# A change to a kernel

A Trainium2 kernel in raw Bass. Each change is traced through the code before it is run; then its result is given, and at the end why.

## The inputs

From the reference program:

~~~python
kernel_name = 'mk_conv_preact_d2_conv_nchw256_r2_5adcac'
_drawn_inputs = setup_inputs
def setup_inputs(seed: int=0):
    np.random.seed(seed)
    _w = jnp.asarray
    def _rec_inputs():
        import jax
        import jax.numpy as jnp
        _gk = jax.random.key(seed)
        x = -0.0003929 + 0.9999 * jax.random.normal(jax.random.fold_in(_gk, 1), (16, 128, 32, 32), jnp.float32)
        return x
    x = _rec_inputs()
    def _L0_conv_setup():
        import jax, jax.numpy as jnp
        import numpy as np
        from jax import lax
        BN_EPS = 1e-05
        key = jax.random.key(seed)
        ks = jax.random.split(key, 4)
        B, C1, H, W = (16, 128, 32, 32)
        E, C2, K = (4, 128, 3)
        x = jax.random.normal(ks[0], (B, C1, H, W), dtype=jnp.float32)
        w_route = jax.random.normal(ks[1], (E, C1), dtype=jnp.float32) * 0.02
        b_route = jnp.zeros((E,), dtype=jnp.float32)
        w_experts = jax.random.normal(ks[2], (E, C2, C1, K, K), dtype=jnp.float32) * 0.02
        bn_gamma = jnp.ones((C2,), dtype=jnp.float32)
        bn_beta = jnp.zeros((C2,), dtype=jnp.float32)
        bn_mean = jnp.zeros((C2,), dtype=jnp.float32)
        bn_var = jnp.ones((C2,), dtype=jnp.float32)
        return {'x': x, 'w_route': w_route, 'b_route': b_route, 'w_experts': w_experts, 'bn_gamma': bn_gamma, 'bn_beta': bn_beta, 'bn_mean': bn_mean, 'bn_var': bn_var}
    _L0_conv_all = _L0_conv_setup()
    _L0_conv_in = {k: v for k, v in _L0_conv_all.items() if k in ('w_route', 'b_route', 'w_experts', 'bn_gamma', 'bn_beta', 'bn_mean', 'bn_var')}
    del _L0_conv_all
    def _L1_conv_setup():
        import jax, jax.numpy as jnp
        import numpy as np
        key = jax.random.key(seed)
        kx, kw = jax.random.split(key)
        x = jax.random.normal(kx, (32, 128, 56, 56), dtype=jnp.float32)
        W = jax.random.normal(kw, (128, 128, 3, 3), dtype=jnp.float32)
        return {'x': x, 'W': W}
    _L1_conv_all = _L1_conv_setup()
    _L1_conv_in = {k: v for k, v in _L1_conv_all.items() if k in ('W',)}
    del _L1_conv_all
    return {'x': x, 'L0_conv_w_route': _L0_conv_in['w_route'], 'L0_conv_b_route': _L0_conv_in['b_route'], 'L0_conv_w_experts': _L0_conv_in['w_experts'], 'L0_conv_bn_gamma': _L0_conv_in['bn_gamma'], 'L0_conv_bn_beta': _L0_conv_in['bn_beta'], 'L0_conv_bn_mean': _L0_conv_in['bn_mean'], 'L0_conv_bn_var': _L0_conv_in['bn_var'], 'L1_conv_W': _L1_conv_in['W']}
def setup_inputs(seed=0):
    import zlib
    import numpy as np
    out = dict(_drawn_inputs(seed))
    spreads = {'L0_conv_b_route': (0.0, 0.381),
     'L0_conv_bn_gamma': (1.0, 0.2),
     'L0_conv_bn_beta': (0.0, 0.1),
     'L0_conv_bn_mean': (0.0, 0.1),
     'L0_conv_bn_var': (1.0, 0.2)}
    factors = {'L0_conv_w_route': 52.774}
    for name, (base, spread) in spreads.items():
        noise = np.random.default_rng([zlib.crc32(name.encode()), seed]).standard_normal(out[name].shape)
        drawn = base * np.exp(spread * noise) if base else spread * noise
        out[name] = jnp.asarray(drawn.astype(out[name].dtype))
    for name, factor in factors.items():
        out[name] = (out[name] * factor).astype(out[name].dtype)
    return out
~~~

## The kernel

This version passes the check below. Parts that the changes do not touch are left out, as marked.

~~~python
from contextlib import ExitStack
import numpy as np
import concourse.bass as bass
from concourse import mybir
F32 = mybir.dt.float32
F16 = mybir.dt.float16
I32 = mybir.dt.int32
ALU = mybir.AluOpType
ACT = mybir.ActivationFunctionType
B, C, H, W = 16, 128, 32, 32
E, K = 4, 3
HW = H * W
GSIZE = 4
PH = H + 2
KCO = K * C
BANK = 512
GN_EPS = 1e-5
BN_EPS = 1e-5
ACT_SCALE = 256.0
TILES, TROWS = H // 4, 4
POINTS = 6
M1, M2, P1, P2, P0, PINF = range(POINTS)
INVERSE_SCALE = -1.0 / 6.0
K_ZERO, K_INF = -1.5, -6.0
P1_SUM = 6.0
G0, G2, G1 = 0, 1, 2
KX_ORDER = (1, 0, 2)
KX_PLACE = {kx: n for n, kx in enumerate(KX_ORDER)}
DIRECT_PARTS = ((G1, 0, 1), (G1, 1, 3), (G0, 0, 3), (G2, 0, 3))
SLOT_ROW = {G0: 0, G1: 1, G2: 2}
TAP_ORDER = (4, 3, 5, 1, 0, 2, 7, 6, 8)
MID, IN = 0, 1
LAG = 3
CHAINS = B + LAG
LATE = 1
LAST_TILES = 6
LAST_ROWS = LAST_TILES * TROWS
LAST_REST = H - LAST_ROWS + 1
LAST_SCALE = 64.0
RING = 3
SCALED_FROM = 3
QUARTERS = 4
WARM = (40, 8, 15, 26)
FIRST_MIX = tuple((p, x) for p in range(4) for x in (1, 2, 3))
P_GAMMA, P_BETA, P_MEAN, P_VAR, P_WROUTE, P_BROUTE, P_COLS = 0, 1, 2, 3, 4, 8, 12
def build(nc, x, w_experts, w_sign, params, out):
# ... lines 47 to 50 left out
    with ExitStack() as ctx:
        def sb(name, shape, dt=F32):
            return ctx.enter_context(nc.sbuf_tensor(name, shape, dt))
        def psum(name, shape):
            return ctx.enter_context(nc.psum_tensor(name, shape, F32))
        def sem(name):
            return ctx.enter_context(nc.semaphore(name))
        X = sb("X", [C, B, PH, W])
        we = sb("we", [C, K, K, E, C])
        U = [sb(f"U{p}", [C, K, KCO]) for p in range(RING)]
        UM = [sb(f"UM{p}", [C, 4, KCO]) for p in range(2)]
# ... lines 62 to 65 left out
        V = [sb(f"V{p}", [C, TILES, POINTS, W]) for p in range(2)]
# ... lines 67 to 139 left out
        ps = psum("ps", [C, BANK])
# ... lines 141 to 165 left out
        less_ready = sem("less_ready")
        dev_ready = sem("dev_ready")
        dev2_ready = sem("dev2_ready")
        spread_ready = sem("spread_ready")
# ... lines 170 to 175 left out
        pooled_ready = sem("pooled_ready")
        logits_ready = sem("logits_ready")
# ... lines 178 to 189 left out
        xn_ready = sem("xn_ready")
        centre_ready = sem("centre_ready")
        pads_ready = sem("pads_ready")
        xn_top_ready = sem("xn_top_ready")
# ... lines 194 to 225 left out
        h_ready = sem("h_ready")
        hi_ready = sem("hi_ready")
        hn_ready = sem("hn_ready")
        lo_ready = sem("lo_ready")
# ... lines 230 to 235 left out
        ND = 1
        DVE_RESIDUAL = (0, B - 1)
        def img(i):
            return X[:, i, 1:1 + H, :].rearrange("p h w -> p (h w)")
        def quarter(q):
            n = HW // QUARTERS
            return img(0)[:, q * n:(q + 1) * n]
        def flat(ap):
            return ap.rearrange("p a b -> p (a b)")
        def flat3(ap):
            return ap.rearrange("p t k w -> p (t k w)")
        def wait(eng, s, n):
            if n > 0:
                eng.wait_ge(s, n)
        def rank(t):
            return max(t - ND, 0)
        def mixes_before(t):
            return len(DIRECT_PARTS) * (E - 1) * min(t, ND) + sum(E - first_mix(i) for i in range(ND, t))
        def first_mix(i):
            return 2 if i >= SCALED_FROM else 1
        def firsts_before(t):
            return len(DIRECT_PARTS) * min(t, ND) + rank(t)
        def kernel_part(u, part):
            slot, a, b = DIRECT_PARTS[part]
            return u[:, slot, a * C:b * C].rearrange("p (k n) -> p k n", k=b - a)
        def expert_part(e, part):
            slot, a, b = DIRECT_PARTS[part]
            return we[:, slot, a:b, e, :]
        def expert(e):
            return we[:].rearrange("p g k e n -> p (g k) e n")[:, :, e, :]
        def nine(u):
            return u[:].rearrange("p g (k n) -> p (g k) n", k=K)
        def tap_weights(row, kx):
            return row[:, KX_PLACE[kx] * C:(KX_PLACE[kx] + 1) * C]
        def direct_bank(i):
            return (pc, pd)[i + 2 - ND]
        def cols(c):
            return (IN if c < LAG else MID), (2 if c < B else 1)
        def small_bank(c):
            return pc[:, c - 1, :] if c in (1, 2) else ps[:]
        def in_one(c):
            return LAG <= c < CHAINS - 1
        def nm(c, k):
            return stats[:, c, k:k + 1]
        def spread(c, k):
            return stats[:, c, 3 - k:4 - k]
        def gstats(c, a, b, step=1):
            return small_bank(c)[:, 256 + 4 * c + a:256 + 4 * c + b:step]
        def gnm(c, k):
            return gstats(c, k, k + 1)
        def gvar(c, k):
            return gstats(c, 3 - k, 4 - k)
        def by_shuffles(c):
            return LAG < c < CHAINS - 1
        def group_means(c, a, b):
            return (gsum[:, c, a:b], 1.0 / GSIZE) if by_shuffles(c) else (gstats(c, a, b), 1.0)
        def gnm_chain(c):
            return c + 1 if c < LAG else LAG + 1
        def logits(c):
            return flat3(pa[:])[:, 0:E] if c == 0 else small_bank(c)[:, 128 + E * c:128 + E * (c + 1)]
        def dma_added_before(i):
            return sum(1 for j in range(i % 2, i, 2) if j not in DVE_RESIDUAL)
        def h_before(i):
            return sum(2 if j == 0 else 1 for j in DVE_RESIDUAL if j < i)
        def wait_h(eng, i):
            if i in (0, B - 1):
                eng.wait_ge(h_ready, h_before(i) + 2)
            elif i in DVE_RESIDUAL:
                eng.wait_ge(h_ready, h_before(i) + 1)
            else:
                eng.wait_ge(added[i % 2], 16 * (dma_added_before(i) + 1))
        def silus(i):
            return i + 2 + (i == B - 1)
        def his(i):
            return i + 2
        def plane(part, i):
            return part[i % 2][:, 0:HW].rearrange("p (h w) -> p h w", w=W)
        def last_points(part):
            n = LAST_TILES * POINTS * W
            return part[(B - 1) % 2][:, 0:n].rearrange("p (t k w) -> p t k w", k=POINTS, w=W)
        def last_rest(part):
            n = LAST_TILES * POINTS * W
            return part[(B - 1) % 2][:, n:n + LAST_REST * W].rearrange("p (h w) -> p h w", w=W)
        def columns_to(c):
            return sum(cols(k)[1] - cols(k)[0] for k in range(1, c + 1))
        def mixed_to(part, x):
            return FIRST_MIX.index((part, x)) + 1
        def reach(k, first, last, size):
            return max(first, 1 - k), min(last, size + 1 - k)
        block = ctx.enter_context(nc.Block())
        @block.sync
        def _(sp):
            def load(i):
                sp.dma_start(img(i), x_v[i, :, :]).then_inc(x_loaded[i], 16)
            def load_part(part):
                slot, a, b = DIRECT_PARTS[part]
                sp.dma_start(we[:, slot, a:b, :, :], w_experts[:, SLOT_ROW[slot], a:b, :, :]) \
                  .then_inc(we_loaded[part], 16)
            for q in (0, 2):
                sp.dma_start(quarter(q), x_quarters[0, q, :, :]).then_inc(x_quarter_loaded[q], 16)
            sp.dma_start(prm[:], params).then_inc(prm_loaded, 16)
            load_part(0)
            load(1)
            load_part(1)
            load_part(2)
            load_part(3)
            load(2)
            load(3)
            sp.dma_start(ws_raw[:], ws_v).then_inc(ws_loaded, 16)
            for i in range(4, B):
                sp.wait_ge(x_loaded[i - 3], 16)
                load(i)
            for i in range(B - LATE):
                wait_h(sp, i)
                sp.dma_start(out_v[i, :, :], img(i)).then_inc(h_stored[i], 16)
            sp.wait_ge(out_ready, 2)
            sp.dma_start(out_v[B - 1, :, 0:LAST_ROWS * W], img(B - 1)[:, 0:LAST_ROWS * W]).then_inc(stored, 16)
            sp.wait_ge(stored, 32)
            for p in range(2):
                sp.wait_ge(out_added[p], 16 * ((B - LATE + 1 - p) // 2))
        @block.gpsimd
        def _(pool):
# ... lines 358 to 365 left out
            def residual(i):
                pool.wait_ge(silu_ready, silus(i))
                g.dma_start(img(i), flat3(y[i % 2][:]), accum_op=ALU.add).then_inc(added[i % 2], 16)
            def add_scaled(i):
                pool.wait_ge(mix_first, firsts_before(i) + 1)
                pool.wait_ge(scaled_ready, i - SCALED_FROM + 1)
                g.dma_start(flat(U[i % RING][:]), scaled[:], accum_op=ALU.add).then_inc(scaled_added, 16)
# ... lines 373 to 397 left out
                    add_output(t - 2)
                if ND <= t < B and t not in DVE_RESIDUAL:
                    residual(t)
                if t + LAG - 1 < B:
                    add_scaled(t + LAG - 1)
        @block.tensor
        def _(pe):
            mm_ = nc.tensor.matmul
            def warm(products):
                for n in range(products):
                    mm_(pd[:, 0, 0:C], ones16[:], ones16[:], start=True, stop=True)
            def first_group_mean():
                pe.wait_ge(agg_ready, 1)
                mm_(gnm(0, IN), gneg[:], agg[0][:, 0:1], start=True, stop=True).then_inc(gnm_ready, 1)
            def wait_bank(c):
                if c > 2:
                    wait(pe, nbias_mid_ready, c - LAG)
                    pe.wait_ge(nbias_in_ready, 1)
                    pe.wait_ge(centre_ready, 2 * (min(c, B) - 1))
                    pe.wait_ge(dev_ready, min(c, B) - 1)
                    pe.wait_ge(th_ready, min(c, B))
            def group_mean(c):
                k = cols(c)[0]
                if k == IN:
                    pe.wait_ge(nm_in_ready, c + 1)
                else:
                    pe.wait_ge(nm_mid_ready, c - LAG + 1)
                wait_bank(c)
                mm_(gnm(c, k), gmat[:], nm(c, k), start=True, stop=True).then_inc(gnm_ready, 1)
            def group_var(c):
                k = cols(c)[0]
                if c == 0:
                    pe.wait_ge(first_spread_ready, 1)
                else:
                    pe.wait_ge(spread_ready, columns_to(c))
                    if c < LAG:
                        pe.wait_ge(centre_ready, 2 * c)
                data = first_spread_col[:] if c == 0 else spread(c, k)
                mm_(gvar(c, k), gmat[:], data, start=True, stop=True).then_inc(gvar_ready, 1)
            def group_stats(c):
                pe.wait_ge(nm_in_ready, c + 1)
                pe.wait_ge(nm_mid_ready, c - LAG + 1)
                pe.wait_ge(spread_ready, columns_to(c))
                wait_bank(c)
                mm_(gstats(c, 0, 4), gmat[:], stats[:, c, 0:4], start=True, stop=True).then_inc(gvar_ready, 1)
            def route_logits(i):
                pe.wait_ge(pooled_ready, i + 1)
                if i > LAG:
                    pe.wait_ge(th_ready, i)
                mm_(logits(i), ones[:], pooled[:, i, :], start=True, stop=True).then_inc(logits_ready, 1)
            def direct_part(i, part, half, some=slice(None)):
                slot, a, b = DIRECT_PARTS[part]
                taps = KX_ORDER[a:b]
                ky = SLOT_ROW[slot]
                last = part == len(DIRECT_PARTS) - 1
                if half == 0:
                    pe.wait_ge(xn_top_ready, 1)
                else:
                    pe.wait_ge(xn_ready, 1)
                pe.wait_ge(mixed, mixed_to(part, E - 1))
                r0, r1 = reach(ky, half * (H // 2), (half + 1) * (H // 2), H)
                rows = direct_bank(i)[:, half, :].rearrange("p (h w) -> p h w", w=W)
                for kx in taps[some]:
                    c0, c1 = reach(kx, 0, W, W)
                    mm = mm_(rows[:, r0 - half * (H // 2):r1 - half * (H // 2), c0:c1],
                             tap_weights(U[i % RING][:, slot, :], kx),
                             xn[:, r0 + ky:r1 + ky, c0 + kx - 1:c1 + kx - 1],
                             start=(part == 0), stop=(last and kx == taps[-1]))
                if last and kx == taps[-1]:
                    mm.then_inc(direct_ready, 1)
            def point(t, bank, j, k, weights, taps=KX_ORDER):
                for kx in taps:
                    c0, c1 = reach(kx, 0, W, W)
                    mm = mm_(bank[:, :, j, c0:c1], tap_weights(weights, kx),
                             V[t % 2][:, :, k, c0 + kx - 1:c1 + kx - 1], start=(kx == KX_ORDER[0]),
                             stop=(kx == KX_ORDER[-1]))
                return mm
            def minus_points(t):
                r = rank(t)
                pe.wait_ge(v_ready, 5 * r + 2)
                wait(pe, minus_ready, r)
                for j, k in enumerate((M1, M2)):
                    pe.wait_ge(kernel_ready, 4 * r + k + 1)
                    mm = point(t, pb, j, k, UM[t % 2][:, k, :])
                mm.then_inc(m_ready, 1)
            def plus_point(t, j, taps=KX_ORDER):
                r = rank(t)
                pe.wait_ge(v_ready, 5 * r + 4)
                wait(pe, sums_ready, 2 * r)
                k = (P1, P2)[j]
                pe.wait_ge(kernel_ready, 4 * r + k + 1)
                mm = point(t, pa, j, k, UM[t % 2][:, k, :], taps)
                if j == 1 and taps[-1] == KX_ORDER[-1]:
                    mm.then_inc(m_ready, 1)
            def end_points(t):
                r = rank(t)
                pe.wait_ge(v_ready, 5 * r + 5)
                wait(pe, y_ready, 4 * r)
                for j, (k, slot) in enumerate(((P0, G0), (PINF, G2))):
                    mm = point(t, pe_, j, k, U[t % RING][:, slot, :])
                mm.then_inc(m_ready, 1)
            def product(i, part, tap, first, last):
                ky, kx = tap // K, tap % K
                r0, r1 = reach(ky, first // W, last // W, H)
                c0, c1 = reach(kx, 0, W, W)
                rows = pc[:, first // BANK, 0:last - first].rearrange("p (h w) -> p h w", w=W)
                mm = mm_(rows[:, r0 - first // W:r1 - first // W, c0:c1], ws[:, tap * C:(tap + 1) * C],
                         plane((hi, lo)[part], i)[:, r0 + ky - 1:r1 + ky - 1, c0 + kx - 1:c1 + kx - 1],
                         start=(part == 0 and tap == TAP_ORDER[0]), stop=(part == 1 and tap == TAP_ORDER[-1]))
                if part == 1 and tap == TAP_ORDER[-1]:
                    mm.then_inc(conv_ready, 1)
            def sign_half(i, part, half, taps=TAP_ORDER):
                if part == 0:
                    pe.wait_ge(hi_ready, 1 if i == half == 0 else his(i))
                    if half == 0:
                        wait(pe, evacuated, min(i, B - LATE))
                else:
                    pe.wait_ge(lo_ready, i + 1)
                for tap in taps:
                    product(i, part, tap, half * BANK, (half + 1) * BANK)
            def last_pair(part, n):
                r = rank(B)
                bank, points = ((pb, (M1, M2)), (pa, (P1, P2)), (pe_, (P0, PINF)))[n]
                if part == 0:
                    pe.wait_ge(last_hi_ready, n + 1)
                    if n == 0:
                        pe.wait_ge(sign_points_ready, 4)
                        pe.wait_ge(minus_ready, r)
                    elif n == 1:
                        pe.wait_ge(sums_ready, 2 * r)
                    else:
                        pe.wait_ge(y_ready, 4 * r + 2)
                else:
                    pe.wait_ge(last_lo_ready, n + 1)
                for j, k in enumerate(points):
                    weights = ws[:, (k - P0) * 2 * KCO:((k - P0) * 2 + 1) * KCO] if k >= P0 else wpoint[:, k, :]
                    for m, kx in enumerate(KX_ORDER):
                        c0, c1 = reach(kx, 0, W, W)
                        mm = mm_(bank[:, 0:LAST_TILES, j, c0:c1], weights[:, kx * C:(kx + 1) * C],
                                 last_points((hi, lo)[part])[:, :, k, c0 + kx - 1:c1 + kx - 1],
                                 start=(part == j == m == 0), stop=(part == j == 1 and m == K - 1))
                if part == 1:
                    mm.then_inc(last_m_ready, 1)
            def last_residual():
                pe.wait_ge(silu_ready, silus(0))
                pe.wait_ge(eye_ready, 1)
                pe.wait_ge(h_ready, h_before(B - 1) + 2)
                mm_(pd[:, 0, 0:(H - LAST_ROWS) * W], eye[:], img(B - 1)[:, LAST_ROWS * W:HW], start=True, stop=False)
            def last_direct(part):
                (pe.wait_ge(last_hi_ready, 4) if part == 0 else pe.wait_ge(last_lo_ready, 4))
                rows = pd[:, 0, 0:(H - LAST_ROWS) * W].rearrange("p (h w) -> p h w", w=W)
                for tap in TAP_ORDER:
                    ky, kx = tap // K, tap % K
                    r0, r1 = reach(ky, LAST_ROWS, H, H)
                    c0, c1 = reach(kx, 0, W, W)
                    first = r0 + ky - 1 - (LAST_ROWS - 1)
                    mm = mm_(rows[:, r0 - LAST_ROWS:r1 - LAST_ROWS, c0:c1], ws[:, tap * C:(tap + 1) * C],
                             last_rest((hi, lo)[part])[:, first:first + r1 - r0, c0 + kx - 1:c1 + kx - 1],
                             start=False, stop=(part == 1 and tap == TAP_ORDER[-1]))
                if part == 1:
                    mm.then_inc(last_m_ready, 1)
# ... lines 559 to 628 left out
        def _(act):
# ... lines 630 to 640 left out
            def mean_mid(i):
                c = i + LAG
                act.wait_ge(silu_ready, silus(i))
                activation(nm(c, MID), ysum[:, i:i + 1], ACT.Identity, bias=nm(i, IN),
                           scale=-1.0 / HW).then_inc(nm_mid_ready, 1)
            def var_mid(i):
                c = i + LAG
                wait_h(act, i)
                act.wait_ge(nm_mid_ready, i + 1)
                wait(act, var_mid_ready, i)
                activation(junk["mid"][:], img(i), ACT.Square, bias=nm(c, MID),
                           accum_out=var[:, c, MID:MID + 1]).then_inc(var_mid_ready, 1)
# ... lines 653 to 661 left out
            def last_variance():
                i, c = B - 1, CHAINS - 1
                act.wait_ge(nm_mid_ready, i + 1)
                for half in range(2):
                    act.wait_ge(h_ready, h_before(i) + half + 1)
                    wait(act, var_mid_ready, i + half)
                    activation(junk["mid"][:, 0:BANK], img(i)[:, half * BANK:(half + 1) * BANK], ACT.Square,
                               bias=nm(c, MID),
                               accum_out=(var[:, c, MID:MID + 1], last_var[:])[half]).then_inc(var_mid_ready, 1)
                    if half == 0:
                        squares(c)
                        act.wait_ge(dev2_ready, c)
# ... lines 674 to 696 left out
            def add_variance(c, k):
                act.wait_ge(dev2_ready, c)
                if k == IN:
                    act.wait_ge(var_in_ready, c + 1)
                else:
                    act.wait_ge(var_mid_ready, c - LAG + 1)
                activation(spread(c, k), dev2[:, c, k:k + 1], ACT.Identity, bias=var[:, c, k:k + 1],
                           scale=float(HW)).then_inc(spread_ready, 1)
            def deviation(c):
                if c < B:
                    act.wait_ge(nm_in_ready, c + 1)
                    mean, share = group_means(c, IN, IN + 1)
                    activation(dev[:, c:c + 1], mean, ACT.Identity, bias=nm(c, IN), scale=-share) \
                        .then_inc(dev_ready, 1)
            def deviations(c):
                squares(c)
                deviation(c)
                add_variance(c, IN)
            def variance(c):
                k = cols(c)[0]
                last = c == CHAINS - 1
                act.wait_ge(gvar_ready, LAG + 2 if last else c + 1)
                activation(ve[:, c, k:k + 1], gvar(c, k), ACT.Identity, bias=epsilon[:, last:last + 1],
                           scale=1.0 / (HW * (LAST_SCALE if last else ACT_SCALE) ** 2)).then_inc(ve_ready, 1)
            def wait_group(c):
                if by_shuffles(c):
# ... lines 723 to 725 left out
            def variances(c):
                a, b = cols(c)
                wait_group(c)
                means, share = group_means(c, a, b)
                activation(gdev2[:, c, a:b], means, ACT.Square, bias=base[:, 0:1],
                           scale=share).then_inc(gdev2_ready, 1)
                act.wait_ge(gdev2_ready, c - LAG + 1)
                activation(less[:, c, a:b], gdev2[:, c, a:b], ACT.Identity, bias=epsilon[:, 0:1],
                           scale=-1.0 / ACT_SCALE ** 2).then_inc(less_ready, 1)
                act.wait_ge(less_ready, c - LAG + 1)
                for k in range(a, b):
                    spreads, share = group_means(c, 3 - k, 4 - k)
                    op = activation(ve[:, c, k:k + 1], spreads, ACT.Identity,
                                    bias=less[:, c, k:k + 1], scale=share / (HW * ACT_SCALE ** 2))
                op.then_inc(ve_ready, 1)
            def middle_mean(c):
                activation(gmid[:, c:c + 1], gsum[:, c, MID:MID + 1], ACT.Copy, scale=1.0 / GSIZE) \
                    .then_inc(gmid_ready, 1)
            def bias(c, k):
                act.wait_ge(rstd_ready, c + 1)
                if by_shuffles(c):
                    act.wait_ge(gmid_ready, c - LAG)
                activation(nbias[:, c, k:k + 1], gmid[:, c:c + 1] if by_shuffles(c) else gnm(c, k), ACT.Copy,
                           scale=rstd[:, c, k:k + 1]).then_inc((nbias_mid_ready, nbias_in_ready)[k], 1)
            def pooled_plane(i):
                act.wait_ge(dev_ready, i)
                act.wait_ge(rstd_ready, i + 1)
                activation(zr[:, i:i + 1], dev[:, i:i + 1], ACT.Copy, scale=rstd[:, i, IN:IN + 1]) \
                    .then_inc(zr_ready, 1)
            def centring(i):
                if in_one(i):
                    wait_group(i)
                    mean, share = group_means(i, IN, IN + 1)
                else:
                    act.wait_ge(gnm_ready, gnm_chain(i))
                    mean, share = gnm(i, IN), 1.0
                for n, factor in enumerate((1.0, P1_SUM)):
                    activation(centre[:, i, n:n + 1], mean, ACT.Copy, scale=-factor * share).then_inc(centre_ready, 1)
            def pads(i):
                act.wait_ge(centre_ready, 2 * i)
                activation(X[:, i, 0:PH:PH - 1, :], ones[:, 0:2 * W].rearrange("p (a w) -> p a w", a=2), ACT.Copy,
                           scale=centre[:, i, 0:1]).then_inc(pads_ready, 1)
            def normalise_rows(i, first, last):
                act.wait_ge(nbias_in_ready, i + 1)
                activation(xn[:, 1 + first:1 + last, :],
                           img(i).rearrange("p (h w) -> p h w", h=H)[:, first:last, :], ACT.Identity,
                           bias=nbias[:, i, IN:IN + 1], scale=rstd[:, i, IN:IN + 1]).then_inc(xn_ready, 1)
            def routing(i):
# ... lines 774 to 778 left out
                else:
                    act.wait_ge(rstd_ready, i + 1)
                    activation(route[:, i, :], th[:, i, :], ACT.Identity, bias=rstd[:, i, IN:IN + 1],
                               scale=rstd[:, i, IN:IN + 1]).then_inc(route_ready, 1)
            def mix(i):
                act.wait_ge(route_ready, i + 1)
                if i - RING >= ND:
                    act.wait_ge(m_ready, 3 * (rank(i - RING) + 1))
                elif i - RING >= 0:
                    act.wait_ge(direct_ready, 2 * (i - RING + 1))
                for part in range(len(DIRECT_PARTS)):
                    act.wait_ge(we_loaded[part], 16)
                activation(nine(U[i % RING]), expert(0), ACT.Copy,
                           scale=route[:, i, 0:1]).then_inc(mix_first, 1)
            def scale_second(i):
                wait(act, scaled_added, 16 * (i - SCALED_FROM))
                activation(scaled[:].rearrange("p (g n) -> p g n", n=C), expert(1), ACT.Copy,
                           scale=route[:, i, 1:2]).then_inc(scaled_ready, 1)
            def mix_first_part(i, part):
                act.wait_ge(route_ready, i + 1)
                act.wait_ge(we_loaded[part], 16)
                activation(kernel_part(U[i % RING], part), expert_part(0, part), ACT.Copy,
                           scale=route[:, i, 0:1]).then_inc(mix_first, 1)
            def sign_weights(first, last):
                act.wait_ge(ws_loaded, 16)
                activation(ws[:, first * C:last * C], ws_raw[:, first * C:last * C], ACT.Sign).then_inc(ws_ready, 1)
            def copy_minus(t):
                r = rank(t)
                act.wait_ge(m_ready, 3 * r + 1)
                wait(act, sums_ready, 2 * r)
                activation(minus[:], flat3(pb[:]), ACT.Copy).then_inc(minus_ready, 1)
            def silu(i):
                if i < B - 1:
                    act.wait_ge(y_ready, 4 * (rank(i) + 1))
                    activation(flat3(y[i % 2][:]), flat3(y[i % 2][:]), ACT.Silu, bias=bn_shift[:, 0:1],
                               scale=bn_tiles[:, 0:1], accum_out=ysum[:, i:i + 1]).then_inc(silu_ready, 1)
                else:
                    for half in range(2):
                        act.wait_ge(y_ready, 4 * rank(i) + 4 + 2 * half)
                        part = flat3(y[i % 2][:, half * (TILES // 2):(half + 1) * (TILES // 2), :, :])
                        activation(part, part, ACT.Silu, bias=bn_shift[:, 0:1], scale=bn_tiles[:, 0:1],
                                   accum_out=(ysum[:, i:i + 1], last_ysum[:])[half]).then_inc(silu_ready, 1)
            def first_silu(half):
                act.wait_ge(bn_ready, 5)
                act.wait_ge(direct_ready, half + 1)
                activation(flat3(y[0][:])[:, half * BANK:(half + 1) * BANK], direct_bank(0)[:, half, :], ACT.Silu,
                           bias=bn_shift[:, 0:1], scale=bn_direct[:, 0:1],
                           accum_out=(ysum[:, 0:1], first_ysum[:])[half]).then_inc(silu_ready, 1)
            def first_half_mean():
                act.wait_ge(silu_ready, 1)
                activation(first_nm[:], ysum[:, 0:1], ACT.Identity, bias=nm(0, IN), scale=-1.0 / HW) \
                    .then_inc(first_nm_ready, 1)
            def first_mean():
                act.wait_ge(silu_ready, 2)
                act.wait_ge(first_nm_ready, 1)
                activation(nm(LAG, MID), first_ysum[:], ACT.Identity, bias=first_nm[:, 0:1],
                           scale=-1.0 / HW).then_inc(nm_mid_ready, 1)
            def split_hi(i):
                c = i + LAG
                act.wait_ge(nbias_mid_ready, i + 1)
                if i >= 2:
                    act.wait_ge(conv_ready, 2 * (i - 1))
                for first, last in ((0, H // 2 + 1), (H // 2 + 1, H)) if i == 0 else ((0, H),):
                    activation(plane(hi, i)[:, first:last, :], img(i).rearrange("p (h w) -> p h w", h=H)[:, first:last, :],
                               ACT.Identity, bias=nbias[:, c, MID:MID + 1], scale=rstd[:, c, MID:MID + 1]) \
                        .then_inc(hi_ready, 1)
            def split_hn(i):
                c = i + LAG
                wait(act, lo_ready, i)
                activation(hn[:], img(i), ACT.Identity, bias=nbias[:, c, MID:MID + 1],
                           scale=rstd[:, c, MID:MID + 1]).then_inc(hn_ready, 1)
            def last_hi():
                c = CHAINS - 1
                act.wait_ge(rstd_ready, c + 1)
                act.wait_ge(conv_ready, 2 * (B - 2))
                for n, k in enumerate((M1, P1, P0)):
                    act.wait_ge(last_v_ready, (2, 4, 5)[n])
                    activation(last_points(hi)[:, :, k:k + 2, :], V[0][:, 0:LAST_TILES, k:k + 2, :], ACT.Copy,
                               scale=rstd[:, c, MID:MID + 1]).then_inc(last_hi_ready, 1)
                activation(last_rest(hi), xn[:, LAST_ROWS:H + 1, :], ACT.Copy,
                           scale=rstd[:, c, MID:MID + 1]).then_inc(last_hi_ready, 1)
            def last_copy_minus():
                act.wait_ge(last_m_ready, 1)
                act.wait_ge(sums_ready, 2 * rank(B))
                activation(minus[:, 0:LAST_TILES * 2 * W], flat3(pb[:])[:, 0:LAST_TILES * 2 * W],
                           ACT.Copy).then_inc(last_minus_ready, 1)
            def last_direct_out():
                act.wait_ge(last_m_ready, 3)
                activation(last_out, pd[:, 0, 0:(H - LAST_ROWS) * W], ACT.Copy,
                           scale=1.0 / LAST_SCALE).then_inc(last_out_ready, 1)
                act.wait_ge(last_out_ready, 1)
                act.dma_start(out_v[B - 1, :, LAST_ROWS * W:HW], last_out).then_inc(stored, 16)
            def evacuate(i):
                act.wait_ge(conv_ready, 2 * (i + 1))
                if i >= 2:
                    act.wait_ge(out_added[i % 2], 16 * (i // 2))
                activation(ev[i % 2][:], flat(pc[:]), ACT.Copy, scale=1.0 / ACT_SCALE).then_inc(evacuated, 1)
            for q in (1, 3):
                act.dma_start(quarter(q), x_quarters[0, q, :, :]).then_inc(x_quarter_loaded[q], 16)
            act.wait_ge(zeroed, 1)
            activation(warm_out[:], nhalf[:, 0:1], ACT.Silu)
            act.wait_ge(zeroed, 6)
            bias(0, IN)
            routing(0)
            mix_first_part(0, 0)
            normalise_rows(0, H // 2 + 1, H)
            mix_first_part(0, 1)
            mean_in(1)
            mix_first_part(0, 2)
            var_in(1)
            deviations(1)
            centring(1)
            mix_first_part(0, 3)
            variance(1)
            pads(1)
            mean_in(2)
            pooled_plane(1)
            var_in(2)
            routing(1)
            mix(1)
            deviations(2)
            centring(2)
            sign_weights(0, 4)
            variance(2)
            pads(2)
            mean_in(3)
            pooled_plane(2)
            var_in(3)
            routing(2)
            mix(2)
            first_silu(0)
            first_half_mean()
            sign_weights(4, K * K)
            first_silu(1)
            first_mean()
            squares(LAG)
            add_variance(LAG, IN)
            var_mid(0)
            add_variance(LAG, MID)
            copy_minus(1)
            for t in range(1, B):
                c = t + LAG - 1
                if t > 1:
                    var_mid(t - 1)
                    add_variance(c, MID)
                variances(c)
                if t > 1:
                    middle_mean(c)
                if t > 1:
                    copy_minus(t)
                    evacuate(t - 2)
                bias(c, MID)
                split_hi(t - 1)
                deviation(c)
                if c < B:
                    centring(c)
                    pads(c)
                    pooled_plane(c)
                split_hn(t - 1)
                if t == 1:
                    silu(t)
                    mean_mid(t)
                if t > 1:
                    silu(t)
                if 1 < t < B - 1:
                    mean_mid(t)
                if c + 1 < B:
                    mean_in(c + 1)
                if c + 1 < B:
                    var_in(c + 1)
                if c + 1 < CHAINS - 1:
                    squares(c + 1)
                if c + 1 < B:
                    add_variance(c + 1, IN)
                if c < B:
                    routing(c)
                    mix(c)
                    scale_second(c)
            last_mean()
            last_variance()
            variance(CHAINS - 1)
            last_hi()
            evacuate(B - 2)
            last_copy_minus()
            last_direct_out()
        @block.vector
        def _(dve):
            v = nc.vector
            def group_matrix():
                dve.wait_ge(gdist_ready, 1)
                v.tensor_scalar(gge[:], gdist[:], -float(GSIZE - 1), 1.0 / GSIZE, ALU.is_ge, ALU.mult) \
                 .then_inc(gge_ready, 1)
                dve.wait_ge(gge_ready, 1)
                v.scalar_tensor_tensor(out=gmat[:], in0=gdist[:], scalar=0.0, in1=gge[:], op0=ALU.is_le,
                                       op1=ALU.mult).then_inc(gmat_ready, 1)
                dve.wait_ge(gmat_ready, 1)
                v.tensor_scalar(gneg[:], gmat[:], -1.0, None, ALU.mult).then_inc(gmat_ready, 1)
            def parameters():
                dve.wait_ge(prm_loaded, 16)
                v.tensor_scalar(bn_ve[:], prm[:, P_VAR:P_VAR + 1], BN_EPS, None, ALU.add).then_inc(bn_ve_ready, 1)
                v.tensor_scalar(bshare[:], prm[:, P_BROUTE:P_BROUTE + E], 1.0 / C, None, ALU.mult) \
                 .then_inc(route_prm_ready, 1)
                v.tensor_scalar(wroute[:], prm[:, P_WROUTE:P_WROUTE + E], -1.0 / ACT_SCALE, None, ALU.mult) \
                 .then_inc(route_prm_ready, 1)
            def bn_factor():
                dve.wait_ge(bn_rs_ready, 1)
                v.tensor_tensor(bn_full[:], bn_rs[:], prm[:, P_GAMMA:P_GAMMA + 1], ALU.mult).then_inc(bn_ready, 1)
# ... lines 986 to 995 left out
            def part_stats(i, n):
                size = HW // parts[i].shape[1]
                v.bn_stats(parts[i][:, n, :], img(i)[:, n * size:(n + 1) * size]).then_inc(parts_ready, 1)
            def aggregate(i):
                dve.wait_ge(parts_ready, QUARTERS + 2 * i)
                v.bn_aggr(agg[i][:], parts[i][:]).then_inc(agg_ready, 1)
# ... lines 1002 to 1027 left out
            def top_rows():
                dve.wait_ge(nbias_in_ready, 1)
                dve.wait_ge(zeroed, 5)
                last = H // 2 + 1
                v.tensor_scalar(xn[:, 1:1 + last, :], img(0).rearrange("p (h w) -> p h w", h=H)[:, 0:last, :],
                                rstd[:, 0, IN:IN + 1], nbias[:, 0, IN:IN + 1], ALU.mult, ALU.add) \
                 .then_inc(xn_top_ready, 1)
# ... lines 1035 to 1050 left out
            def pool_routes(c):
                if c < B:
                    dve.wait_ge(zr_ready, c)
                    v.scalar_tensor_tensor(out=pooled[:, c, :], in0=wroute[:], scalar=zr[:, c:c + 1], in1=bshare[:],
                                           op0=ALU.mult, op1=ALU.add).then_inc(pooled_ready, 1)
            def mix_part(part, e):
# ... lines 1057 to 1061 left out
                v.scalar_tensor_tensor(out=u, in0=expert_part(e, part), scalar=route[:, 0, e:e + 1],
                                       in1=u, op0=ALU.mult, op1=ALU.add).then_inc(mixed, 1)
            def mix(i, e):
                if i < ND or i >= B:
                    return
                if e < first_mix(i):
                    return
                if e > first_mix(i):
                    dve.wait_ge(mixed, mixes_before(i) + e - first_mix(i))
                elif e == 1:
                    dve.wait_ge(mix_first, firsts_before(i) + 1)
                else:
                    dve.wait_ge(scaled_added, 16 * (i - SCALED_FROM + 1))
                v.scalar_tensor_tensor(out=nine(U[i % RING]), in0=expert(e), scalar=route[:, i, e:e + 1],
                                       in1=nine(U[i % RING]), op0=ALU.mult, op1=ALU.add).then_inc(mixed, 1)
            def even_rows(i):
                if i < ND or i >= B:
                    return
                u = U[i % RING]
                dve.wait_ge(mixed, mixes_before(i + 1))
                v.tensor_tensor(even[:, 0, :], u[:, G0, :], u[:, G2, :], ALU.add).then_inc(even_ready, 1)
                v.scalar_tensor_tensor(out=even[:, 1, :], in0=u[:, G2, :], scalar=4.0, in1=u[:, G0, :],
                                       op0=ALU.mult, op1=ALU.add).then_inc(even_ready, 1)
            def kernel_rows(i, sign):
                if i < ND or i >= B:
                    return
                u, um, r = U[i % RING], UM[i % 2], rank(i)
                first = M1 if sign < 0 else P1
                dve.wait_ge(even_ready, 2 * r + 1)
                v.tensor_tensor(um[:, first, :], even[:, 0, :], u[:, G1, :], ALU.subtract if sign < 0 else ALU.add) \
                 .then_inc(kernel_ready, 1)
                dve.wait_ge(even_ready, 2 * r + 2)
                v.scalar_tensor_tensor(out=um[:, first + 1, :], in0=u[:, G1, :], scalar=2.0 * sign,
                                       in1=even[:, 1, :], op0=ALU.mult, op1=ALU.add).then_inc(kernel_ready, 1)
            def all_rows(i):
# ... lines 1097 to 1103 left out
            def inner_rows(i):
                if i < ND or i >= B:
                    return
                rows = lambda first: X[:, i, first:first + H, :].rearrange("p (t k) w -> p t (k w)", k=TROWS)
                v.tensor_tensor(f_rows[:].rearrange("p t k w -> p t (k w)"), rows(2)[:, :, W:3 * W],
                                rows(0)[:, :, W:3 * W], ALU.subtract).then_inc(f_ready, 1)
            def transform_minus(i):
                if i < ND or i >= B:
                    return
                r, vi = rank(i), V[i % 2]
                dve.wait_ge(e_ready, r + 1)
                v.tensor_tensor(vi[:, :, M1, :], e_rows[:, :, 2, :], e_rows[:, :, 1, :], ALU.subtract) \
                 .then_inc(v_ready, 1)
                dve.wait_ge(f_ready, r + 1)
                v.scalar_tensor_tensor(out=vi[:, :, M2, :], in0=f_rows[:, :, 0, :], scalar=-2.0,
                                       in1=f_rows[:, :, 1, :], op0=ALU.mult, op1=ALU.add).then_inc(v_ready, 1)
            def transform_plus(i):
                if i < ND or i >= B:
                    return
                vi = V[i % 2]
                v.scalar_tensor_tensor(out=vi[:, :, P1, :], in0=e_rows[:, :, 2, :], scalar=centre[:, i, 1:2],
                                       in1=e_rows[:, :, 1, :], op0=ALU.add, op1=ALU.add).then_inc(v_ready, 1)
                v.scalar_tensor_tensor(out=vi[:, :, P2, :], in0=f_rows[:, :, 0, :], scalar=2.0,
                                       in1=f_rows[:, :, 1, :], op0=ALU.mult, op1=ALU.add).then_inc(v_ready, 1)
            def transform_ends(i):
                if i < ND or i >= B:
                    return
                vi = V[i % 2]
                er = e_rows[:].rearrange("p t k w -> p t (k w)")
                v.tensor_tensor(vi[:].rearrange("p t k w -> p t (k w)")[:, :, P0 * W:(PINF + 1) * W],
                                er[:, :, 2 * W:4 * W], er[:, :, 0:2 * W], ALU.subtract).then_inc(v_ready, 1)
            def inverse_sums(t):
                r = rank(t)
                dve.wait_ge(minus_ready, r + 1)
                dve.wait_ge(m_ready, 3 * r + 2)
                v.tensor_tensor(flat3(sums[:]), flat3(pa[:]), minus[:], ALU.add).then_inc(sums_ready, 1)
                v.tensor_tensor(flat3(diffs[:]), flat3(pa[:]), minus[:], ALU.subtract).then_inc(sums_ready, 1)
            def inverse_inner(t):
                r, yt = rank(t), y[t % 2]
                dve.wait_ge(sums_ready, 2 * r + 1)
                v.scalar_tensor_tensor(out=outer[:, :, 0, :], in0=sums[:, :, 1, :], scalar=-0.25, in1=sums[:, :, 0, :],
                                       op0=ALU.mult, op1=ALU.add).then_inc(outer_ready, 1)
                dve.wait_ge(sums_ready, 2 * r + 2)
                v.scalar_tensor_tensor(out=outer[:, :, 1, :], in0=diffs[:, :, 1, :], scalar=-2.0,
                                       in1=diffs[:, :, 0, :], op0=ALU.mult, op1=ALU.add).then_inc(outer_ready, 1)
                if t >= 2:
                    if t - 2 in DVE_RESIDUAL:
                        dve.wait_ge(h_ready, h_before(t - 1))
                    else:
                        dve.wait_ge(added[t % 2], 16 * (dma_added_before(t - 2) + 1))
                v.scalar_tensor_tensor(out=yt[:, :, 1, :], in0=diffs[:, :, 1, :], scalar=-0.5, in1=diffs[:, :, 0, :],
                                       op0=ALU.mult, op1=ALU.add).then_inc(y_ready, 1)
                v.tensor_tensor(yt[:, :, 2, :], sums[:, :, 0, :], sums[:, :, 1, :], ALU.subtract).then_inc(y_ready, 1)
            def inverse_outer(t):
                r, yt = rank(t), y[t % 2]
                dve.wait_ge(outer_ready, 2 * r + 2)
                dve.wait_ge(m_ready, 3 * r + 3)
                for a, b in ((0, TILES // 2), (TILES // 2, TILES)) if t == B - 1 else ((0, TILES),):
                    for k, row, scale in ((0, 0, K_ZERO), (1, 3, K_INF)):
                        v.scalar_tensor_tensor(out=yt[:, a:b, row, :], in0=pe_[:, a:b, k, :], scalar=scale,
                                               in1=outer[:, a:b, k, :], op0=ALU.mult, op1=ALU.add) \
                         .then_inc(y_ready, 1)
            def first_residual():
                for half in range(2):
                    dve.wait_ge(silu_ready, half + 1)
                    part = slice(half * BANK, (half + 1) * BANK)
                    v.tensor_tensor(img(0)[:, part], flat3(y[0][:])[:, part], img(0)[:, part], ALU.add) \
                     .then_inc(h_ready, 1)
            def residual_last():
                i = B - 1
                for half in range(2):
                    dve.wait_ge(silu_ready, silus(i) - 1 + half)
                    part = img(i)[:, half * BANK:(half + 1) * BANK]
                    rows = flat3(y[i % 2][:, half * (TILES // 2):(half + 1) * (TILES // 2), :, :])
                    v.tensor_tensor(part, rows, part, ALU.add).then_inc(h_ready, 1)
            def low_part(i):
                dve.wait_ge(hn_ready, i + 1)
                dve.wait_ge(hi_ready, his(i))
                if i >= 2:
                    dve.wait_ge(conv_ready, 2 * (i - 1))
                v.tensor_tensor(lo[i % 2][:, 0:HW], hn[:], hi[i % 2][:, 0:HW], ALU.subtract).then_inc(lo_ready, 1)
# ... lines 1185 to 1208 left out
            def last_rows_of_points():
                dve.wait_ge(centred, 1)
                n = LAST_ROWS
                v.scalar_tensor_tensor(out=flat3(e_rows[:, 0:LAST_TILES]), in0=flat(xn[:, 0:n, :]), scalar=-4.0,
                                       in1=flat(xn[:, 2:2 + n, :]), op0=ALU.mult, op1=ALU.add) \
                 .then_inc(last_e_ready, 1)
                rows = lambda first: xn[:, first:first + n, :].rearrange("p (t k) w -> p t (k w)", k=TROWS)
                v.tensor_tensor(f_rows[:, 0:LAST_TILES].rearrange("p t k w -> p t (k w)"), rows(2)[:, :, W:3 * W],
                                rows(0)[:, :, W:3 * W], ALU.subtract).then_inc(last_f_ready, 1)
# ... lines 1218 to 1276 left out
            for q in range(QUARTERS):
                dve.wait_ge(x_quarter_loaded[q], 16)
                part_stats(0, q)
            aggregate(0)
            parameters()
            columns(0)
            first_spread()
            first_routes()
            first_variance()
            first_pooled()
            top_rows()
            for part in range(2):
                for x in (1, 2, 3):
                    mix_part(part, x)
            bn_factor()
            bn_scales()
            bn_offset()
            for x in (1, 2, 3):
                mix_part(2, x)
            for x in (1, 2, 3):
                mix_part(3, x)
            pool_routes(1)
            all_rows(1)
            inner_rows(1)
            transform_minus(1)
            transform_plus(1)
            transform_ends(1)
            mix(1, 1)
            mix(1, 2)
            pool_routes(2)
            mix(1, 3)
            even_rows(1)
            kernel_rows(1, -1)
            kernel_rows(1, 1)
            for t in range(1, B):
                if t == B - 1:
                    group_sums(t + LAG - 1)
                    sign_points()
                if t == 1:
                    first_residual()
                all_rows(t + 1)
                inner_rows(t + 1)
                if 1 < t < B - 1:
                    group_sums(t + LAG - 1)
                transform_minus(t + 1)
                transform_plus(t + 1)
                transform_ends(t + 1)
                mix(t + 1, 1)
                inverse_sums(t)
                inverse_inner(t)
                inverse_outer(t)
                pool_routes(t + LAG - 1)
                low_part(t - 1)
                mix(t + 1, 2)
                mix(t + 1, 3)
                even_rows(t + 1)
                kernel_rows(t + 1, -1)
                kernel_rows(t + 1, 1)
            residual_last()
            centre_last()
            last_rows_of_points()
            last_transform()
            last_low_parts()
            last_inverse()
            last_outputs()
def kernel(x, L0_conv_w_route, L0_conv_b_route, L0_conv_w_experts, L0_conv_bn_gamma, L0_conv_bn_beta,
           L0_conv_bn_mean, L0_conv_bn_var, L1_conv_W):
    import concourse.bacc as bacc
    from concourse.bass_utils import run_bass_kernel_spmd
    lay = np.ascontiguousarray
    bn = [np.asarray(a)[:, None] for a in (L0_conv_bn_gamma, L0_conv_bn_beta, L0_conv_bn_mean, L0_conv_bn_var)]
    params = bn + [np.asarray(L0_conv_w_route).T, np.broadcast_to(np.asarray(L0_conv_b_route)[None, :], (C, E))]
    arrays = {
        "x": lay(x),
        "w_experts": lay(np.transpose(np.asarray(L0_conv_w_experts), (2, 3, 4, 0, 1))[:, :, list(KX_ORDER)]),
        "w_sign": lay(np.transpose(np.asarray(L1_conv_W), (1, 2, 3, 0))),
        "params": lay(np.concatenate(params, axis=1)),
    }
    nc = bacc.Bacc("TRN2", target_bir_lowering=False, num_devices=1)
    args = [nc.dram_tensor(n, a.shape, mybir.dt.from_np(a.dtype), kind="ExternalInput").ap() for n, a in arrays.items()]
    out = nc.dram_tensor("out", (B, C, H, W), F32, kind="ExternalOutput").ap()
    build(nc, *args, out)
    r = run_bass_kernel_spmd(nc, [arrays], core_ids=[0])
    return r.results[0]["out"]
~~~

## The check

Each version is built for the chip and then run in the instruction-level simulator with its race detector on. The run must end, and the outputs must be finite and agree with the reference within bounds. A version can fail by a data race, a semaphore race, a deadlock, NaN or inf, wrong values, a read of memory that it has not written, or a refusal by the build. The simulator fills memory that was never written with NaN and refuses most reads of bytes that still belong to an earlier tile.

## Change 1, to the kernel above

~~~diff
--- before.py
+++ after.py
@@ -307,7 +307,7 @@
         def silus(i):
             return i + 2 + (i == B - 1)
         def his(i):
-            return i + 2
+            return 2 * (i + 1)
         def plane(part, i):
             return part[i % 2][:, 0:HW].rearrange("p (h w) -> p h w", w=W)
         def last_points(part):
@@ -508,7 +508,7 @@
                     mm.then_inc(conv_ready, 1)
             def sign_half(i, part, half, taps=TAP_ORDER):
                 if part == 0:
-                    pe.wait_ge(hi_ready, 1 if i == half == 0 else his(i))
+                    pe.wait_ge(hi_ready, his(i) - (half == 0))
                     if half == 0:
                         wait(pe, evacuated, min(i, B - LATE))
                 else:
@@ -838,7 +838,7 @@
                 act.wait_ge(nbias_mid_ready, i + 1)
                 if i >= 2:
                     act.wait_ge(conv_ready, 2 * (i - 1))
-                for first, last in ((0, H // 2 + 1), (H // 2 + 1, H)) if i == 0 else ((0, H),):
+                for first, last in ((0, H // 2 + 1), (H // 2 + 1, H)):
                     activation(plane(hi, i)[:, first:last, :], img(i).rearrange("p (h w) -> p h w", h=H)[:, first:last, :],
                                ACT.Identity, bias=nbias[:, c, MID:MID + 1], scale=rstd[:, c, MID:MID + 1]) \
                         .then_inc(hi_ready, 1)
@@ -921,20 +921,19 @@
                 if t > 1:
                     var_mid(t - 1)
                     add_variance(c, MID)
+                    evacuate(t - 2)
                 variances(c)
                 if t > 1:
                     middle_mean(c)
-                if t > 1:
                     copy_minus(t)
-                    evacuate(t - 2)
                 bias(c, MID)
                 split_hi(t - 1)
+                split_hn(t - 1)
                 deviation(c)
                 if c < B:
+                    pooled_plane(c)
                     centring(c)
                     pads(c)
-                    pooled_plane(c)
-                split_hn(t - 1)
                 if t == 1:
                     silu(t)
                     mean_mid(t)
@@ -1321,12 +1320,15 @@
                 transform_minus(t + 1)
                 transform_plus(t + 1)
                 transform_ends(t + 1)
-                mix(t + 1, 1)
+                if t > 1:
+                    mix(t + 1, 1)
                 inverse_sums(t)
                 inverse_inner(t)
                 inverse_outer(t)
+                if t == 1:
+                    mix(t + 1, 1)
+                low_part(t - 1)
                 pool_routes(t + LAG - 1)
-                low_part(t - 1)
                 mix(t + 1, 2)
                 mix(t + 1, 3)
                 even_rows(t + 1)
~~~

### Trace

1. The diff, hunk by hunk.
- `his(i)` becomes `2 * (i + 1)`: counts on `hi_ready`.
- `sign_half`, part 0: the wait becomes `his(i) - (half == 0)`; operands are `hi` and the `pc` banks.
- `split_hi` writes two pieces for every image.
- The ACT loop: `evacuate(t - 2)` moves ahead of `variances(c)` and `copy_minus(t)`; `split_hn` moves ahead of `deviation`; `pooled_plane(c)` moves ahead of `centring(c)` and `pads(c)`.
- The DVE loop: `mix(2, 1)` moves behind `inverse_outer(1)`; `low_part(t-1)` moves ahead of `pool_routes`.

2. Do the new `hi_ready` counts match? `split_hi(0)` raises it to 1 and 2, image 1 to 3 and 4, image 7 to 15 and 16, image 14 to 29 and 30. `sign_half(i, 0, 0)` waits for 2i+1 and half 1 for 2i+2. Only ACT increments it among the printed lines, and its queue is strict FIFO. `low_part` waits for 2i+2. The counts agree.

3. Does the first piece cover half 0? Output rows 0..15 with a 3-row kernel read input rows 0..16; the piece is rows 0 to 17 exclusive. Half 1 reads 15..31, covered by both pieces. For reuse of `hi[i % 2]`, `act.wait_ge(conv_ready, 2 * (i - 1))` precedes both pieces, so image i-2 is finished; its `low_part` read precedes that convolution through `lo_ready`.

4. Can the earlier `evacuate(t - 2)` deadlock? It waits for `conv_ready` 2(t-1). At t=2 that is image 0, whose `hi` and `lo` come from ACT and DVE trip 1; at t=15 it is image 13, from trip 14. The printed point products of trip t need `minus_ready` r, `sums_ready` 2r and `y_ready` 4r, all from trip t-1 or before it, not `copy_minus(t)`. PE's loop order is in left-out lines. No printed line forms a cycle.

5. Does the later `mix(2, 1)` break a count? Between the two places stand `inverse_sums(1)`, `inverse_inner(1)` and `inverse_outer(1)`, none waiting on `mixed`. `mix(2, 2)` still follows it. For t>1, t+1≥3 gives `first_mix` 2, so `e < first_mix(i)` returns at once. The guard removes nothing there.

6. Does `low_part` first block `pool_routes`? It needs `hn_ready` t and `hi_ready` 2t, both now issued before `pooled_plane(c)`. These need `nbias_mid_ready`, `lo_ready` t-1 from the `low_part` of the trip before, and older convolutions, not `pooled`. Nothing printed goes round.

7. What did `centring` before `pooled_plane` order? Take t=1, c=3. `in_one(3)` is true, `by_shuffles(3)` is false since `LAG < c` fails, so `group_means(3, ...)` is `gstats(3, ...)` in `small_bank(3)`, which is `ps`, column 268 on. So `centring(3)` makes two ACT reads of bank `ps`. `logits(3)` also lies in `ps`, columns 140 to 143, on all partitions: the same bank and quadrants.

8. What holds `route_logits(3)` back? It waits for `pooled_ready` 4; `if i > LAG` is false for 3, so there is no `th_ready` wait. `pooled_ready` 4 comes from `pool_routes(3)`, which waits for `zr_ready` 3, from `pooled_plane(3)`. Before the change that increment followed both `centring(3)` reads on FIFO ACT. Now it precedes them: `pooled_plane(3)` waits for `dev_ready` 3 and `rstd_ready` 4, neither after `centring(3)`.

9. Does another edge cover it? `low_part(0)` hangs on `hn_ready` 1, now issued before `deviation(3)`. DVE's other trip-1 work before `pool_routes(3)` shows no wait on centre 3 in printed lines. `wait_bank(3)` in `group_stats(3)` waits only for `centre_ready` 4, images 1 and 2. A later ACT result could cover it, but `routing(3)` in the same trip presumably consumes these logits (partly left out), and the printed PE waits name none of `pads(3)`, `silu(1)` or `mean_in(4)`. So ACT reads and a PE write of one bank are unordered. The Trainium skill's PSUM page says such a pair collides even at disjoint columns.

10. Later trips: `by_shuffles(c)` holds for c=4..17, so `centring` then reads `gsum`, and the swap exposes no `ps` read. The exposure is c=3 only, once.

11. Weighing: counts, halves and DVE moves close. The remaining fault is `centring(3)` against `route_logits(3)` in `ps`; values would probably stay right, but the bank conflict has no ordering edge in the printed code. A left-out PE wait could still cover it. The forecast is a data race.

Verdict before the run: it fails with a data race (chance of passing: 27 in 100).

### Result

The version failed with a data race.

~~~text
PsumBankConflict: PSUM bank conflict (core 0): PE WRITE(ps) and the earlier Activation READ(ps) both use PSUM bank 7, partitions 0-31, and nothing orders them: the earlier instruction is Activation instruction #62 and engine PE is only synchronized with Activation instructions through #60.
Prior Instruction I-1841 : ACT Activation out=[dt.float32@centre_set+7:[[32, 128], [1, 1]]] in=[dt.float32@ps_set+269:[[512, 128], [1, 1]], 0, -6, 0] func=ActivationFunctionType.Copy  update:S[centre_ready]++1
Current Instruction I-500 :  PE Matmult wait:S[pooled_ready]>=4 out=[dt.float32@ps_set+140:[[512, 128], [1, 4]]] in=[dt.float32@pooled_set+12:[[64, 128], [1, 4]], dt.float32@ones_set:[[128, 128], [1, 128]]] start_tensor_calc=True stop_tensor_calc=True tile_size=(128, 128) tile_position=(0, 0)  update:S[logits_ready]++1
~~~

## Trying a fix

Steps 7 to 9 found it: Activation #62 is `centring(3)`'s second read, at `ps` column 269; the PE write at 140 is `route_logits(3)`, released by `pooled_ready` 4. PE must also wait for `centre_ready` 6; waiting there keeps the earlier `pooled_plane`.

~~~diff
--- before.py
+++ after.py
@@ -443,4 +443,6 @@
             def route_logits(i):
                 pe.wait_ge(pooled_ready, i + 1)
+                if i == LAG:
+                    pe.wait_ge(centre_ready, 2 * i)
                 if i > LAG:
                     pe.wait_ge(th_ready, i)
~~~

Images 1 to 3 raise `centre_ready` by two each, so 6 means both reads of `ps` have completed. `centring(3)` follows `pooled_plane(3)` on ACT and needs no result of `route_logits(3)`, so the wait closes no printed cycle. Later increments are ordered behind the counted ones. From image 4 `centring` reads `gsum`. The remaining risk is a second fault among the moved calls, in left-out lines; a pass is likely. Chance of passing: 85 in 100.

The patched version passed the check.

The passing run confirms that `centre_ready` 6 orders the PE write to `ps` behind the reads of `centring(3)`; the patched version was not run on a chip. It cures the fault and keeps every moved line. It gives up the overlap of `route_logits(3)`, and of the matmuls queued behind it, with `centring(3)`; for `route_logits(3)` itself the bank forbids that overlap. The moved `evacuate`, `split_hn` and `mix(2, 1)` passed together, so no one of them is proven alone.

## Why change 1 failed

The rule, from the Trainium skill's PSUM page: two engines that access one bank and quadrant at the same time collide at any columns. A chip run would be harmed if they overlapped: error 1004, and the read possibly returning wrong data, in a smaller share of the elements for smaller reads than for a whole-bank read, by the page (not run). Before the change, `pooled_plane(3)` stood behind `centring(3)` on the in-order ACT queue, so the `zr_ready` increment protected the reads.

The trace in hindsight. The forecast of the trace was right, by the right cause. Step 8 decided it, with step 7's bank finding.

Step 11, "values would probably stay right", is not settled: the result reports only the conflict, and by the PSUM page a read that does overlap the write on a chip can return wrong data. Step 9, `wait_bank(3)` "waits only for `centre_ready` 4", is too narrow: it also waits for `nbias_in_ready` 1, `dev_ready` 2 and `th_ready` 3, none of which covers `centring(3)`.

Steps 4 and 9 leaned on left-out PE order and `routing`. The failing run settles step 11's doubt: no unseen wait covered the pair. The pass of the patched version shows that step 4's order of `evacuate` does not deadlock, and that the wait added to `route_logits` closes no cycle through the PE order and the body of `wait_group`, which are left out.

To carry over. When an increment on an in-order engine moves ahead of PSUM reads or writes, check whether another engine's access to that bank and quadrant, read or write and even at other columns, was ordered only through that increment, especially at a boundary index such as `i == LAG` that a guard skips.
